# A change to a kernel

A Trainium2 kernel in raw Bass. Each change is traced through the code before it is run; then its result is given, and at the end why.

## The inputs

The reference program's inputs, by name, type and shape:

~~~text
x: float32 [12500, 128]
src: int32 [200000]
dst: int32 [200000]
edge_attr_4: float32 [200000, 4]
edge_weight: float32 [200000]
node_vec1: float32 [12500, 1]
L0_gnn_sc_ws: float32 [32, 32]
L0_gnn_sc_wv: float32 [32, 32]
L0_gnn_lin1_ws: float32 [32, 32]
L0_gnn_lin1_wv: float32 [32, 32]
L0_gnn_fc_w1: float32 [8, 64]
L0_gnn_fc_w2: float32 [64, 64]
L0_gnn_fc_w3: float32 [64, 128]
L0_gnn_lin2_ws: float32 [64, 32]
L0_gnn_lin2_wv: float32 [64, 32]
L0_gnn_alpha_w: float32 [64, 1]
~~~

## The kernel

This version passes the check below. Parts that the changes do not touch are left out, as marked.

~~~python
from contextlib import ExitStack
import numpy as np
import concourse.bass as bass
from concourse import mybir
F32 = mybir.dt.float32
I32 = mybir.dt.int32
ALU = mybir.AluOpType
ACT = mybir.ActivationFunctionType
AX_X = mybir.AxisListType.X
P = 128
NODES, DIM = 12500, 128
EDGES = 200000
MUL, RBF, HID = 32, 8, 64
CUTOFF = 6.0
EPS = 1e-5
TILES = 6
GROUP = TILES * P
SLOTS = 4
QUAD = SLOTS * GROUP
ITERS = EDGES // QUAD
assert EDGES - ITERS * QUAD <= GROUP
HALF = QUAD // 2
SEGS = 16
SEG = QUAD // SEGS
UNIT = 2 * SEG
UNITS = HALF // UNIT
EDGES_PAD = (ITERS + 2) * QUAD
DCOLS = EDGES_PAD // P
GROUPS = (ITERS + 1) * SLOTS
OFFSET = [(u % 2) * HALF + (u // 2) * GROUP for u in range(SLOTS)]
NO_NODE = 1 << 20
NBLK = -(-NODES // P)
NB = 4
STEPS = NBLK // NB
REST = NBLK - STEPS * NB
REST_ROWS = [min(P, NODES - (STEPS * NB + j) * P) for j in range(REST)]
MSG = 8 * MUL
COLS = MSG + 1
TINY = 2e-5
FAR = 65536.0
ROUND = 1.5 * 2 ** 23
TURN = float(np.nextafter(np.float32(2 * np.pi), np.float32(0)))
# ... lines 43 to 45 left out
def gnn_kernel(nc, x, src, dst, sh, dist, node_vec, sc_ws, sc_wv, lin1_ws, lin1_wv,
               fc_w1, fc_w2, fc_w3, lin2_ws, lin2_wv, alpha_w, out):
    lin_table = nc.dram_tensor("lin_table", [NODES, DIM], F32, kind="Internal").ap()
    sc_table = nc.dram_tensor("sc_table", [NODES, DIM], F32, kind="Internal").ap()
    a_table = nc.dram_tensor("a_table", [EDGES_PAD], F32, kind="Internal").ap()
    q_table = nc.dram_tensor("q_table", [EDGES_PAD], F32, kind="Internal").ap()
    key_table = nc.dram_tensor("key_table", [GROUPS * GROUP], F32, kind="Internal").ap()
# ... lines 53 to 55 left out
        lo = (STEPS * NB + j) * P
        return table[lo:lo + REST_ROWS[j], :]
    def group_blocks():
        return [(b, min(P, GROUPS - b * P)) for b in range(-(-GROUPS // P))]
    GB = len(group_blocks())
    def edges(i, u):
        return bass.ds(i * QUAD + OFFSET[u], GROUP)
    with ExitStack() as top:
        def sb(name, shape, dt=F32, ctx=top):
            return ctx.enter_context(nc.sbuf_tensor(name, shape, dt))
        agg = sb("agg", [P, (NBLK + 1) * COLS])
        ident = sb("ident", [P, P])
# ... lines 68 to 78 left out
        win_lo = sb("win_lo", [P, GB])
# ... lines 80 to 86 left out
        with ExitStack() as st:
            def s1(name, shape, dt=F32):
                return sb(name, shape, dt, st)
            def sem(name):
                return st.enter_context(nc.semaphore(name))
            XB, OB = 6, 3
            xq = s1("xq", [P, XB, NB, DIM])
            bn = s1("bn", [P, XB, NB, 6])
            mean_var = s1("mean_var", [P, XB, NB, 2])
            eps = s1("eps", [P, 1])
            std = s1("std", [P, XB, NB])
            rstd = s1("rstd", [P, XB, NB])
            shift = s1("shift", [P, XB, NB])
# ... lines 100 to 131 left out
            psT = st.enter_context(nc.psum_tensor("psT", [P, 2, NB * P], F32))
            psN = st.enter_context(nc.psum_tensor("psN", [P, 2, NB, 2 * DIM], F32))
            psW = st.enter_context(nc.psum_tensor("psW", [P, 512], F32))
            psA = st.enter_context(nc.psum_tensor("psA", [P, 512], F32))
# ... lines 136 to 139 left out
            w_nodes_in, w_edges_in, a_out, q_out, wv_landed, first_src = sem("w_nodes_in"), sem("w_edges_in"), sem("a_out"), sem("q_out"), sem("wv_landed"), sem("first_src")
            zeroed, shaped, iotas, ones_set = sem("zeroed"), sem("shaped"), sem("iotas"), sem("ones_set")
# ... lines 142 to 144 left out
            attr_turned, attr_ready = sem("attr_turned"), sem("attr_ready")
            const_step, win_step, spread, span_row = sem("const_step"), sem("win_step"), sem("spread"), sem("span_row")
            abs_ready, dist_step, cos_ready = sem("abs_ready"), sem("dist_step"), sem("cos_ready")
            agg_zero, diag_ready, w_sc_in, w_sc_done, eps_set, dst_real = (
                sem("agg_zero"), sem("diag_ready"), sem("w_sc_in"), sem("w_sc_done"), sem("eps_set"), sem("dst_real"))
            UNROLL = XB
            LOOPS = (STEPS - UNROLL) // UNROLL
            PEELED = LOOPS * UNROLL
            with nc.Block() as block:
                @block.sync
                def _(sp):
                    def load_x(t, j):
# ... lines 157 to 167 left out
                    for b, n in group_blocks():
                        sp.dma_start(dst_i[0:n, b, :], dst[b * P * GROUP:(b * P + n) * GROUP].rearrange("(g e) -> g e", e=GROUP)).then_inc(dst_in[b], 16)
                    sp.wait_ge(zeroed, 1)
                    sp.dma_start(attr_raw[0:NBLK - 1, :], node_vec[0:(NBLK - 1) * P, :].rearrange("(b p) o -> b (p o)", p=P)).then_inc(attr_in, 16)
                    sp.dma_start(attr_raw[NBLK - 1:NBLK, 0:NODES - (NBLK - 1) * P],
                                 node_vec[(NBLK - 1) * P:, :].rearrange("(b p) o -> b (p o)", b=1)).then_inc(attr_in, 16)
                    sp.dma_start(d_in[:], dist.rearrange("(p c) -> p c", p=P)).then_inc(dist_in, 16)
                    for j in range(XB):
                        load_x(0, j)
                    for half in range(2):
                        rows = slice(half * HID, (half + 1) * HID)
                        sp.dma_start(wv_in[rows, :], lin2_wv).then_inc(wv_landed, 16)
                    sp.wait_ge(dist_step, 1)
                    sp.dma_start(a_table.rearrange("(p c) -> p c", p=P), a_all[:]).then_inc(a_out, 16)
                    sp.wait_ge(zeroed, 7)
                    for s in range(SEGS):
                        half, q = s // (SEGS // 2), s % (SEGS // 2)
# ... lines 185 to 222 left out
                def _(pool):
                    pool.memset(attr_raw[:], 0.0).then_inc(zeroed, 1)
                    pool.memset(w_nodes[:], 0.0).then_inc(zeroed, 1)
                    pool.memset(w_sc[:], 0.0).then_inc(zeroed, 1)
                    pool.memset(ident[:], 0.0).then_inc(zeroed, 1)
                    pool.memset(w1[:], 0.0).then_inc(zeroed, 1)
                    pool.memset(w2[:], 0.0).then_inc(zeroed, 1)
                    pool.memset(w_lin2[:], 0.0).then_inc(zeroed, 1)
                    pool.memset(eps[:], EPS).then_inc(eps_set, 1)
                    pool.memset(ones[:], 1.0).then_inc(ones_set, 1)
                    pool.memset(sel_one[:], 1.0).then_inc(ones_set, 1)
                    pool.memset(least[:], 0.0).then_inc(ones_set, 1)
                    pool.memset(span[:], 0.0).then_inc(ones_set, 1)
                    pool.wait_ge(zeroed, 4)
                    pool.affine_select(out=ident[:], in_=ident[:], compare_op=ALU.not_equal, fill=1.0, base=0,
                                       pattern=[[-1, P]], channel_multiplier=1).then_inc(shaped, 1)
                    pool.iota(iota_i[:], pattern=[[1, P]], base=1, channel_multiplier=0).then_inc(iotas, 1)
                    pool.iota(part_i[:], pattern=[[0, 1]], base=0, channel_multiplier=1).then_inc(iotas, 1)
                    pool.iota(freq_i[:], pattern=[[0, SEGS], [1, RBF]], base=1, channel_multiplier=0).then_inc(iotas, 1)
                    pool.wait_ge(ones_set, 2)
                    pool.affine_select(out=sel_one[:], in_=sel_one[:], compare_op=ALU.is_ge, fill=0.0, base=0,
                                       pattern=[[1, P]], channel_multiplier=-RBF).then_inc(shaped, 1)
                    pool.wait_ge(shaped, 2)
                    pool.affine_select(out=sel_one[:], in_=sel_one[:], compare_op=ALU.is_ge, fill=0.0, base=RBF - 1,
                                       pattern=[[-1, P]], channel_multiplier=RBF).then_inc(shaped, 1)
                    pool.memset(agg[:], 0.0).then_inc(agg_zero, 1)
                    def normalize(t, j, blocks=NB):
                        n, b = t * UNROLL + j, j % 2
                        pool.wait_ge(shift_ready, n + 1)
                        at_least(pool, transposed, n - 1)
                        pool.nop(nofuse=True)
                        for k in range(blocks):
                            last = pool.tensor_scalar(h[:, b, k, :], xq[:, j % XB, k, :], rstd[:, j % XB, k:k + 1], shift[:, j % XB, k:k + 1],
                                                      ALU.mult, ALU.add)
                        last.then_inc(h_ready, 1)
                    for j in range(UNROLL):
                        normalize(0, j)
                        if j == 1:
                            pool.wait_ge(dist_step, 2)
                            pool.tensor_scalar(d_abs[:], turns[:], 1.0, ROUND, ALU.mult, ALU.add).then_inc(dist_step, 1)
                        if j == 2:
                            pool.wait_ge(dist_step, 3)
                            pool.tensor_scalar(d_abs[:], d_abs[:], 1.0, -ROUND, ALU.mult, ALU.add).then_inc(dist_step, 1)
                        if j == 3:
                            pool.wait_ge(dist_step, 4)
                            pool.tensor_tensor(turns[:], d_abs[:], turns[:], ALU.subtract).then_inc(dist_step, 1)
                    with pool.Fori(1, LOOPS) as t:
                        for j in range(UNROLL):
                            normalize(t, j)
                    for n in range(PEELED, STEPS + 1):
                        normalize(n // UNROLL, n % UNROLL, NB if n < STEPS else REST)
                        if n == PEELED:
                            pool.wait_ge(cos_ready, 1)
                            pool.tensor_scalar(turns[:], turns[:], 0.5, 0.5, ALU.mult, ALU.add).then_inc(dist_step, 1)
                    pool.wait_ge(dist_step, 8)
                    pool.dma_start(q_table.rearrange("(p c) -> p c", p=P), turns[:]).then_inc(q_out, 16)
                @block.scalar
                def _(act):
                    def sqrt(t, j):
                        n, b = t * UNROLL + j, j % XB
                        act.wait_ge(aggr_done, n * NB + NB)
                        at_least(act, rstd_ready, n - XB + 1)
                        act.activation(std[:, b, :], mean_var[:, b, :, 1], ACT.Sqrt, bias=eps[:, 0:1]).then_inc(std_ready, 1)
                    def copy_hT(t, j, blocks=NB):
                        n, b = t * UNROLL + j, j % 2
# ... lines 288 to 299 left out
                    def step(t, j):
                        n = t * UNROLL + j
                        ahead = not isinstance(n, int)
                        if ahead or n + 3 <= STEPS:
                            sqrt(t, j + 3)
                        if ahead or n + 1 <= STEPS:
                            copy_hT(t, j + 1, NB if ahead or n + 1 < STEPS else REST)
                        evacuate(t, j, NB if ahead or n < STEPS else REST)
                    for b, n in group_blocks():
                        act.wait_ge(dst_in[b], 16)
                        act.activation(dst_f[0:n, b, :], dst_i[0:n, b, :], ACT.Copy).then_inc(dst_real, 1)
                    act.wait_ge(dist_in, 16)
                    act.activation(d_abs[:], d_in[:], ACT.Abs).then_inc(abs_ready, 1)
                    act.wait_ge(zeroed, 3)
                    for w, ws, wv, landed in ((w_nodes, lin1_ws, lin1_wv, w_nodes_in), (w_sc, sc_ws, sc_wv, w_sc_in)):
                        act.dma_start(w[0:MUL, 0:MUL], ws).then_inc(landed, 16)
                        for m in range(3):
                            lo = (m + 1) * MUL
                            act.dma_start(w[MUL + m:DIM:3, lo:lo + MUL], wv).then_inc(landed, 16)
                    act.wait_ge(eps_set, 1)
                    sqrt(0, 0)
                    sqrt(0, 1)
                    sqrt(0, 2)
                    copy_hT(0, 0)
                    act.wait_ge(attr_ready, 2)
                    for j in range(UNROLL):
                        step(0, j)
                    act.wait_ge(dist_step, 5)
                    act.activation(turns[:], turns[:], ACT.Sin, scale=-TURN).then_inc(cos_ready, 1)
                    with act.Fori(1, LOOPS) as t:
                        for j in range(UNROLL):
                            step(t, j)
# ... lines 332 to 334 left out
                def _(pe):
                    def turn(t, j, blocks=NB):
                        n, b = t * UNROLL + j, j % 2
                        pe.wait_ge(h_ready, n + 1)
                        at_least(pe, hT_ready, n - 1)
                        for k in range(blocks):
                            last = pe.transpose(psT[:, b, k * P:(k + 1) * P], h[:, b, k, :], ident[:])
                        last.then_inc(transposed, 1)
                    def product(t, j, blocks=NB):
                        n, b = t * UNROLL + j, j % 2
                        pe.wait_ge(hT_ready, n + 1)
                        at_least(pe, evacuated, n - 1)
                        for k in range(blocks):
                            last = pe.matmul(psN[:, b, k, :], hT[:, b, k * P:(k + 1) * P], w_nodes[:], start=True, stop=True)
                        last.then_inc(nodes_done, 1)
                    pe.wait_ge(shaped, 1)
                    pe.wait_ge(attr_in, 32)
                    pe.transpose(psA[:, 0:NBLK], attr_raw[:], ident[0:NBLK, 0:NBLK]).then_inc(attr_turned, 1)
                    pe.wait_ge(ones_set, 1)
                    pe.wait_ge(diag_ready, GB)
                    for b, n in group_blocks():
                        last = pe.matmul(psW[:, b * P:b * P + n], ones[0:n, :], base_diag[0:n, b, 0:n], start=True, stop=True)
                    last.then_inc(spread, 1)
                    pe.wait_ge(win_step, 7 * GB + 1)
                    pe.wait_ge(attr_ready, 2)
                    pe.matmul(psA[0:1, 0:P], widest[:], ident[:], start=True, stop=True).then_inc(span_row, 1)
                    turn(0, 0)
                    pe.wait_ge(w_nodes_in, 16 * 4)
                    pe.wait_ge(w_sc_done, 2)
                    for j in range(UNROLL):
                        turn(0, j + 1)
                        product(0, j)
                    with pe.Fori(1, LOOPS) as t:
                        for j in range(UNROLL):
                            turn(t, j + 1)
                            product(t, j)
                    for n in range(PEELED, STEPS + 1):
                        if n < STEPS:
                            turn(n // UNROLL, n % UNROLL + 1, NB if n + 1 < STEPS else REST)
                        product(n // UNROLL, n % UNROLL, NB if n < STEPS else REST)
                @block.vector
                def _(dve):
# ... lines 377 to 389 left out
                    def stats(t, j, blocks=NB):
                        n, b = t * UNROLL + j, j % XB
                        landed = 16 * (t + j // XB + 1)
                        dve.wait_ge(x_in[j % XB], landed if blocks == NB else landed - 16 + 16 * REST)
                        for k in range(NB):
                            dve.bn_stats(bn[:, b, k, :], xq[:, j % XB, k, :]).then_inc(bn_done, 1)
                        dve.wait_ge(bn_done, n * NB + NB)
                        dve.nop(nofuse=True)
                        for k in range(NB):
                            dve.bn_aggr(mean_var[:, b, k, :], bn[:, b, k, :]).then_inc(aggr_done, 1)
                    def scales(t, j):
                        n, b = t * UNROLL + j, j % XB
                        dve.wait_ge(std_ready, n + 1)
                        at_least(dve, h_ready, n - XB + 1)
                        dve.reciprocal(rstd[:, b, :], std[:, b, :]).then_inc(rstd_ready, 1)
                        dve.wait_ge(rstd_ready, n + 1)
                        dve.scalar_tensor_tensor(out=shift[:, b, :], in0=mean_var[:, b, :, 0], scalar=-1.0, in1=rstd[:, b, :],
                                                 op0=ALU.mult, op1=ALU.mult).then_inc(shift_ready, 1)
                    def step(t, j):
                        n = t * UNROLL + j
                        ahead = not isinstance(n, int)
                        if ahead or n + 1 <= STEPS:
                            scales(t, j + 1)
                        if ahead or n + 4 <= STEPS:
                            stats(t, j + 4, NB if ahead or n + 4 < STEPS else REST)
                    win = 0
                    dve.wait_ge(ones_set, 4)
                    for b, n in group_blocks():
                        dve.wait_ge(dst_real, b + 1)
                        dve.tensor_scalar(dst_i[0:n, b, :], dst_i[0:n, b, :], P - 1, None, ALU.bitwise_and).then_inc(win_step, 1)
                        dve.tensor_reduce(least[0:n, b:b + 1], dst_f[0:n, b, :], AX_X, ALU.min).then_inc(win_step, 1)
                        dve.scalar_tensor_tensor(out=row1[0:n, b, :], in0=dst_f[0:n, b, :], scalar=float(NODES), in1=dst_f[0:n, b, :],
                                                 op0=ALU.is_lt, op1=ALU.mult).then_inc(win_step, 1)
                        dve.wait_ge(win_step, win + 3)
                        dve.tensor_reduce(most[0:n, b:b + 1], row1[0:n, b, :], AX_X, ALU.max).then_inc(win_step, 1)
                        dve.wait_ge(win_step, win + 4)
                        dve.tensor_scalar(row1[0:n, b, :], dst_i[0:n, b, :], 1.0, None, ALU.add).then_inc(win_step, 1)
                        dve.tensor_scalar(least[0:n, b:b + 1], least[0:n, b:b + 1], float(NODES - 1), None, ALU.min).then_inc(win_step, 1)
                        dve.wait_ge(win_step, win + 6)
                        dve.tensor_tensor(span[0:n, b:b + 1], most[0:n, b:b + 1], least[0:n, b:b + 1], ALU.subtract).then_inc(win_step, 1)
                        dve.tensor_scalar(base_diag[0:n, b, :], ident[0:n, :], least[0:n, b:b + 1], None, ALU.mult).then_inc(diag_ready, 1)
                        win += 7
                    dve.wait_ge(win_step, win)
                    dve.tensor_reduce(widest[:], span[:], AX_X, ALU.max).then_inc(win_step, 1)
                    dve.tensor_scalar(win_lo[:], least[:], float(-P), None, ALU.add).then_inc(win_step, 1)
                    dve.wait_ge(attr_turned, 1)
                    dve.tensor_scalar(attr_lin[:], psA[:, 0:NBLK], float(MUL ** -0.5), None, ALU.mult).then_inc(attr_ready, 1)
                    dve.tensor_scalar(attr_lin2[:], psA[:, 0:NBLK], float((2 * MUL) ** -0.5), None, ALU.mult).then_inc(attr_ready, 1)
                    dve.wait_ge(abs_ready, 1)
                    dve.tensor_scalar(a_all[:], d_abs[:], TINY, FAR, ALU.max, ALU.min).then_inc(dist_step, 1)
                    dve.wait_ge(dist_step, 1)
                    dve.tensor_scalar(turns[:], a_all[:], 1.0 / (2 * CUTOFF), 0.25, ALU.mult, ALU.add).then_inc(dist_step, 1)
                    stats(0, 0)
                    stats(0, 1)
                    stats(0, 2)
                    scales(0, 0)
                    def by_m(t):
                        return t.rearrange("p (c m) -> p m c", m=3)
                    dve.wait_ge(w_sc_in, 16 * 4)
                    dve.tensor_copy(w_nodes[:, DIM:DIM + MUL], w_sc[:, 0:MUL]).then_inc(w_sc_done, 1)
                    dve.tensor_copy(by_m(w_nodes[:, DIM + MUL:]), w_sc[:, MUL:].rearrange("p (m c) -> p m c", m=3)).then_inc(w_sc_done, 1)
                    dve.wait_ge(wv_landed, 16 * 2)
                    for c, half, m in ((0, 1, 0), (1, 0, 1), (1, 1, 2)):
                        rows = slice(half * HID, (half + 1) * HID)
                        dve.tensor_copy(by_m(w_lin2[rows, c, MUL:DIM])[:, m, :], wv_in[rows, :]).then_inc(w_sc_done, 1)
                    stats(0, 3)
                    def reciprocal(part, parts=4):
                        cols = slice(part * DCOLS // parts, (part + 1) * DCOLS // parts)
                        dve.reciprocal(a_all[:, cols], a_all[:, cols]).then_inc(recip_ready, 1)
                    def places():
                        dve.wait_ge(spread, 1)
                        dve.tensor_copy(base_i[:], psW[:, 0:GROUPS]).then_inc(win_step, 1)
                        dve.wait_ge(win_step, win + 3)
                        dve.tensor_scalar(off_i[:], base_i[:], P - 1, None, ALU.bitwise_and).then_inc(win_step, 1)
                        dve.tensor_scalar(blk0_i[:], base_i[0:1, :], 7, None, ALU.logical_shift_right).then_inc(win_step, 1)
                        dve.wait_ge(win_step, win + 4)
                        dve.tensor_copy(at_hi[:], off_i[:]).then_inc(win_step, 1)
                        dve.wait_ge(win_step, win + 6)
                        dve.tensor_scalar(at_lo[:], at_hi[:], part_f[:, 0:1], None, ALU.is_le).then_inc(win_step, 1)
                        dve.tensor_scalar(at_hi[:], at_hi[:], part_f[:, 0:1], None, ALU.is_gt).then_inc(win_step, 1)
                        dve.tensor_scalar(blk_f[:], blk0_i[:], -1.0, None, ALU.add).then_inc(win_step, 1)
                        dve.wait_ge(span_row, 1)
                        dve.tensor_reduce(span_max[:], psA[0:1, 0:P], AX_X, ALU.max).then_inc(win_step, 1)
                        dve.wait_ge(win_step, win + 10)
                        dve.tensor_copy(span_i[:], span_max[:]).then_inc(win_step, 1)
                        dve.wait_ge(win_step, win + 11)
                        dve.tensor_scalar(more_i[:], span_i[:], 7, None, ALU.logical_shift_right).then_inc(win_step, 1)
                        dve.wait_ge(win_step, win + 12)
                        dve.tensor_scalar(passes_i[:], more_i[:], 1.0, None, ALU.add).then_inc(win_step, 1)
                    for j in range(UNROLL):
                        step(0, j)
                        if j == 0:
                            dve.wait_ge(a_out, 16)
                            reciprocal(0)
                        if j == 3:
                            reciprocal(1)
                    with dve.Fori(1, LOOPS) as t:
                        for j in range(UNROLL):
                            step(t, j)
                    for n in range(PEELED, STEPS + 1):
                        step(n // UNROLL, n % UNROLL)
                        if n == PEELED:
                            reciprocal(2)
                        if n == PEELED + 1:
                            places()
                        if n == PEELED + 2:
                            reciprocal(3)
                        if n == PEELED + 4:
                            dve.wait_ge(dist_step, 6)
                            dve.scalar_tensor_tensor(out=turns[:], in0=d_in[:], scalar=CUTOFF, in1=turns[:],
                                                     op0=ALU.is_le, op1=ALU.mult).then_inc(dist_step, 1)
                            dve.wait_ge(dist_step, 7)
                            dve.wait_ge(recip_ready, 4)
                            dve.tensor_tensor(turns[:], turns[:], a_all[:], ALU.mult).then_inc(dist_step, 1)
                    dve.wait_ge(w_edges_in, 16 * (SEGS + 6))
                    dve.wait_ge(const_step, 7)
                    dve.tensor_scalar(w1[:], w1[:], row_scale[:, 0:1], float(CUTOFF / np.pi), ALU.mult, ALU.mult).then_inc(const_step, 1)
                    dve.tensor_scalar(w3[:], w3[:], float(HID ** -0.5), None, ALU.mult).then_inc(const_step, 1)
        passes = nc.values_load(passes_i[0:1, 0:1], min_val=1, max_val=NBLK)
        with ExitStack() as st:
# ... lines 510 to 512 left out
            def sem(name):
                sems.append(st.enter_context(nc.semaphore(name)))
                return sems[-1]
# ... lines 516 to 533 left out
            ps_rbf = st.enter_context(nc.psum_tensor("ps_rbf", [P, 2, 256], F32))
            ps_h1 = st.enter_context(nc.psum_tensor("ps_h1", [P, 2, 512], F32))
            ps_h2 = st.enter_context(nc.psum_tensor("ps_h2", [P, 2, 512], F32))
            ps_w = st.enter_context(nc.psum_tensor("ps_w", [P, 8 * P], F32))
            ps_agg = st.enter_context(nc.psum_tensor("ps_agg", [P, 512], F32))
# ... lines 539 to 572 left out
                    def _(sp):
                        def load_src(i, u):
                            sp.dma_start(src_ix[:, u, :], src[edges(i, u)].rearrange("(p j) -> p j", j=TILES)).then_inc(src_in[u], 16)
                        def load_harm(i, u):
                            sp.dma_start(harm[:, u], sh[edges(i, u), :].rearrange("(p j) m -> p j m", j=TILES)).then_inc(harm_in[u], 16)
                        def load_key(i, u):
                            sp.dma_start(key[:, u, :], key_table[edges(i, u)].rearrange("(p j) -> p j", j=TILES)).then_inc(key_in[u], 16)
                        def load_aq(i):
                            for k, table in enumerate((a_table, q_table)):
                                sp.dma_start(aq[:, k, :], table[bass.ds(i * QUAD, QUAD)].rearrange("(s c) -> s c", s=SEGS)).then_inc(aq_in, 16)
                        load_aq(0)
                        for u in range(SLOTS):
                            load_harm(0, u)
                        for b, n in group_blocks():
                            sp.wait_ge(key_step, 3 + 2 * (b + 1))
                            sp.dma_start(key_table[b * P * GROUP:(b * P + n) * GROUP].rearrange("(g e) -> g e", e=GROUP),
                                         key_all[0:n, b, :]).then_inc(key_out, 16)
                        sp.wait_ge(key_out, 16 * GB)
                        for u in range(SLOTS):
                            load_key(0, u)
                        sp.wait_ge(rbf_spread, 1)
                        load_aq(1)
                        with sp.Fori(0, ITERS) as i:
                            for u in range(SLOTS):
                                sp.wait_ge(gathered[u], 16 * TILES * (i + 1))
                                load_src(i + 1, u)
                                if u == 1:
                                    sp.wait_ge(rbf_spread, i + 2)
                                    load_aq(i + 2)
                                sp.wait_ge(msg_ready, i * SLOTS + u + 1)
                                load_key(i + 1, u)
                                load_harm(i + 1, u)
                        sp.wait_ge(gathered[0], 16 * TILES * (ITERS + 1))
                        for u in range(SLOTS):
                            sp.wait_ge(src_in[u], 16 * ITERS)
                            load_src(0, u)
                        sp.wait_ge(aq_in, 32 * (ITERS + 2))
                        for u in range(SLOTS):
                            sp.wait_ge(src_in[u], 16 * (ITERS + 1))
                            sp.wait_ge(key_in[u], 16 * (ITERS + 1))
                            sp.wait_ge(harm_in[u], 16 * (ITERS + 1))
                    @block.gpsimd
                    def _(pool):
                        def gather(i, u, first=False):
                            if not first:
                                pool.wait_ge(src_in[u], 16 * i)
                                pool.wait_ge(w_s_ready, i * SLOTS + u - SLOTS + 1)
                                pool.nop(nofuse=True)
                            for j in range(TILES):
                                pool.indirect_dma_start(
                                    lin_g[:, u, j, :], None, lin_table,
                                    bass.IndirectOffsetOnAxis(ap=src_ix[:, u, j:j + 1], axis=0)).then_inc(gathered[u], 16)
                        for u in range(SLOTS):
                            gather(0, u, first=True)
                        with pool.Fori(1, ITERS) as i:
                            for u in range(SLOTS):
                                gather(i, u)
                        gather(ITERS, 0)
# ... lines 631 to 838 left out
        with ExitStack() as st:
            def s3(name, shape, dt=F32):
                return sb(name, shape, dt, st)
            def sem(name):
                return st.enter_context(nc.semaphore(name))
            IN = 4
# ... lines 845 to 856 left out
            ps_aT = st.enter_context(nc.psum_tensor("ps_aT", [P, 2, 2, NB * P], F32))
            ps_l2 = st.enter_context(nc.psum_tensor("ps_l2", [P, 2, NB, 256], F32))
# ... lines 859 to 864 left out
            PRE = IN
            LOOPS = (STEPS - 3 - PRE) // IN
            AFTER = PRE + IN * LOOPS
# ... lines 868 to 888 left out
                def _(sp):
                    def load(n, i):
                        if blocks_of(n) == NB:
                            sp.dma_start(x3[:, i], node_rows(x, n)).then_inc(in3[i], 16)
                            sp.dma_start(sc3[:, i], node_rows(sc_table, n)).then_inc(in3[i], 16)
                        else:
                            for r in range(REST):
                                sp.dma_start(x3[0:REST_ROWS[r], i, r], rest_rows(x, r)).then_inc(in3[i], 16)
                                sp.dma_start(sc3[0:REST_ROWS[r], i, r], rest_rows(sc_table, r)).then_inc(in3[i], 16)
                    def body(n, i):
                        b = i % 2
                        sp.wait_ge(new_ready, n + 1)
                        if blocks_of(n) == NB:
                            sp.dma_start(node_rows(out, n), new[:, b]).then_inc(out3[b], 16)
                        else:
                            for r in range(REST):
                                sp.dma_start(rest_rows(out, r), new[0:REST_ROWS[r], b, r]).then_inc(out3[b], 16)
                        if within(n + IN):
                            load(n + IN, i)
                    for i in range(IN):
                        load(i, i)
                    steps(sp, body)
                    for b in range(2):
                        whole = len(range(b, STEPS, 2))
                        sp.wait_ge(out3[b], 16 * (whole + (REST if b == STEPS % 2 else 0)))
                @block.vector
                def _(dve):
                    def update(n, i):
                        if not within(n):
                            return
                        k, b = blocks_of(n), i % 2
                        dve.wait_ge(alpha_ready, n + 1)
                        dve.tensor_tensor(gain[:, b, 0:k], alpha[:, b, 0:k], scale[:, bass.ds(n * NB, k)], ALU.mult).then_inc(gain_ready, 1)
                        dve.wait_ge(in3[i], loads(n, i))
                        at_least(dve, new_ready, n - 1)
                        dve.wait_ge(gain_ready, n + 1)
                        for j in range(k):
                            last = dve.scalar_tensor_tensor(out=layer[:, b, j, :], in0=ps_l2[:, b, j, 0:DIM], scalar=gain[:, b, j:j + 1],
                                                            in1=sc3[:, i, j, :], op0=ALU.mult, op1=ALU.add)
                        last.then_inc(layer_ready, 1)
                    def copy_low(n, b):
                        if not within(n):
                            return
                        k = blocks_of(n)
                        dve.wait_ge(aT_done, n + 1)
                        at_least(dve, l2_done, n - 1)
                        dve.tensor_copy(aggT[:, b, 0, 0:k * P], ps_aT[:, b, 0, 0:k * P]).then_inc(aT_lo, 1)
                    def body(n, i):
                        k, b = blocks_of(n), i % 2
                        copy_low(n + 1, 1 - b)
                        update(n - 1, (i - 1) % IN)
                        dve.wait_ge(l2_done, n + 1)
                        at_least(dve, alpha_ready, n - 1)
                        dve.tensor_tensor(pre[:, b, 0:k], ps_l2[:, b, 0:k, DIM], scale[:, bass.ds(n * NB, k)], ALU.mult).then_inc(pre_ready, 1)
                    counts = agg[:, 0:NBLK * COLS].rearrange("p (b c) -> p b c", c=COLS)[:, :, MSG]
                    dve.tensor_scalar(count[:], counts, 1.0, None, ALU.max).then_inc(count_ready, 1)
                    dve.wait_ge(count_ready, 1)
                    dve.reciprocal(inv[:], count[:]).then_inc(inv_ready, 1)
                    dve.wait_ge(inv_ready, 1)
                    dve.tensor_tensor(scale[:], inv[:], attr_lin2[:], ALU.mult).then_inc(scale_ready, 1)
                    dve.wait_ge(scale_ready, 1)
                    copy_low(0, 0)
                    steps(dve, body)
                    update(STEPS, STEPS % IN)
                @block.scalar
                def _(act):
                    def copy_sums(n, b):
                        if not within(n):
                            return
                        k = blocks_of(n)
                        at_least(act, aT_done, n - 1)
                        act.activation(sums[:, b, 0:k, :], agg_step(n)[:, :, 0:MSG], ACT.Copy).then_inc(sums_copied, 1)
                    def copy_high(n, b):
                        if not within(n):
                            return
                        k = blocks_of(n)
                        act.wait_ge(aT_done, n + 1)
                        at_least(act, l2_done, n - 1)
                        act.activation(aggT[:, b, 1, 0:k * P], ps_aT[:, b, 1, 0:k * P], ACT.Copy).then_inc(aT_hi, 1)
                    def body(n, i):
                        k, b = blocks_of(n), i % 2
                        copy_high(n + 1, 1 - b)
                        copy_sums(n + 3, 1 - b)
                        act.wait_ge(pre_ready, n + 1)
                        at_least(act, gain_ready, n - 1)
                        act.activation(alpha[:, b, 0:k], pre[:, b, 0:k], ACT.Tanh).then_inc(alpha_ready, 1)
                    copy_sums(0, 0)
                    copy_sums(1, 1)
                    copy_high(0, 0)
                    copy_sums(2, 0)
                    steps(act, body)
                @block.tensor
                def _(pe):
                    def turn(n, b):
                        if not within(n):
                            return
                        pe.wait_ge(sums_copied, n + 1)
                        at_least(pe, aT_lo, n - 1)
                        at_least(pe, aT_hi, n - 1)
                        for j in range(blocks_of(n)):
                            for c in range(2):
                                last = pe.transpose(ps_aT[:, b, c, j * P:(j + 1) * P], sums[:, b, j, c * P:(c + 1) * P], ident[:])
                        last.then_inc(aT_done, 1)
                    def body(n, i):
                        b = i % 2
                        pe.wait_ge(aT_lo, n + 1)
                        pe.wait_ge(aT_hi, n + 1)
                        at_least(pe, layer_ready, n - 1)
                        for j in range(blocks_of(n)):
                            cols = slice(j * P, (j + 1) * P)
                            for c in range(2):
                                last = pe.matmul(ps_l2[:, b, j, 0:DIM + 1], aggT[:, b, c, cols], w_lin2[:, c, :], start=(c == 0), stop=(c == 1))
                        last.then_inc(l2_done, 1)
                        turn(n + 2, b)
                    turn(0, 0)
                    turn(1, 1)
                    steps(pe, body)
                @block.gpsimd
                def _(pool):
                    def body(n, i):
                        k, b = blocks_of(n), i % 2
                        pool.wait_ge(layer_ready, n + 1)
                        at_least(pool, out3[b], n // 2 * 16 if isinstance(n, int) else (n - b) * 8)
                        pool.tensor_tensor(new[:, b, 0:k], layer[:, b, 0:k], x3[:, i, 0:k], ALU.add).then_inc(new_ready, 1)
                    steps(pool, body)
def kernel(x, src, dst, edge_attr_4, edge_weight, node_vec1, L0_gnn_sc_ws, L0_gnn_sc_wv, L0_gnn_lin1_ws, L0_gnn_lin1_wv,
# ... lines 1015 to 1029 left out
    for name, a in inputs.items():
        arrays[f"in_{name}"] = np.ascontiguousarray(a)
        args.append(nc.dram_tensor(f"in_{name}", arrays[f"in_{name}"].shape, mybir.dt.from_np(arrays[f"in_{name}"].dtype),
                                   kind="ExternalInput").ap())
    args.append(nc.dram_tensor("out_dram", (NODES, DIM), F32, kind="ExternalOutput").ap())
# ... lines 1035 to 1037 left out
~~~

## The check

Each version is built for the chip and then run in the instruction-level simulator with its race detector on. The run must end, and the outputs must be finite and agree with the reference within bounds. A version can fail by a data race, a semaphore race, a deadlock, NaN or inf, wrong values, a read of memory that it has not written, or a refusal by the build. The simulator fills memory that was never written with NaN and refuses most reads of bytes that still belong to an earlier tile.

## Change 1, to the kernel above

~~~diff
--- before.py
+++ after.py
@@ -93,6 +93,7 @@
             xq = s1("xq", [P, XB, NB, DIM])
             bn = s1("bn", [P, XB, NB, 6])
             mean_var = s1("mean_var", [P, XB, NB, 2])
+            zero = s1("zero", [P, 1])
             eps = s1("eps", [P, 1])
             std = s1("std", [P, XB, NB])
             rstd = s1("rstd", [P, XB, NB])
@@ -145,11 +146,16 @@
             attr_turned, attr_ready = sem("attr_turned"), sem("attr_ready")
             const_step, win_step, spread, span_row = sem("const_step"), sem("win_step"), sem("spread"), sem("span_row")
             abs_ready, dist_step, cos_ready = sem("abs_ready"), sem("dist_step"), sem("cos_ready")
-            agg_zero, diag_ready, w_sc_in, w_sc_done, eps_set, dst_real = (
-                sem("agg_zero"), sem("diag_ready"), sem("w_sc_in"), sem("w_sc_done"), sem("eps_set"), sem("dst_real"))
+            agg_zero, diag_ready, w_sc_in, w_sc_done, zero_set, dst_real = (
+                sem("agg_zero"), sem("diag_ready"), sem("w_sc_in"), sem("w_sc_done"), sem("zero_set"), sem("dst_real"))
             UNROLL = XB
+            AGG = (NBLK + 1) * COLS
+            ZERO_ACT = AGG // 8
+            ZERO_FIRST = AGG // 2
             LOOPS = (STEPS - UNROLL) // UNROLL
             PEELED = LOOPS * UNROLL
+            RECIP = DCOLS // (PEELED - UNROLL)
+            assert RECIP * (PEELED - UNROLL) == DCOLS
             with nc.Block() as block:
                 @block.sync
                 def _(sp):
@@ -174,6 +180,12 @@
                     sp.dma_start(d_in[:], dist.rearrange("(p c) -> p c", p=P)).then_inc(dist_in, 16)
                     for j in range(XB):
                         load_x(0, j)
+                    sp.wait_ge(zeroed, 3)
+                    for w, ws, wv, landed in ((w_nodes, lin1_ws, lin1_wv, w_nodes_in), (w_sc, sc_ws, sc_wv, w_sc_in)):
+                        sp.dma_start(w[0:MUL, 0:MUL], ws).then_inc(landed, 16)
+                        for m in range(3):
+                            lo = (m + 1) * MUL
+                            sp.dma_start(w[MUL + m:DIM:3, lo:lo + MUL], wv).then_inc(landed, 16)
                     for half in range(2):
                         rows = slice(half * HID, (half + 1) * HID)
                         sp.dma_start(wv_in[rows, :], lin2_wv).then_inc(wv_landed, 16)
@@ -228,7 +240,8 @@
                     pool.memset(w1[:], 0.0).then_inc(zeroed, 1)
                     pool.memset(w2[:], 0.0).then_inc(zeroed, 1)
                     pool.memset(w_lin2[:], 0.0).then_inc(zeroed, 1)
-                    pool.memset(eps[:], EPS).then_inc(eps_set, 1)
+                    pool.memset(zero[:], 0.0).then_inc(zero_set, 1)
+                    pool.memset(eps[:], EPS).then_inc(zero_set, 1)
                     pool.memset(ones[:], 1.0).then_inc(ones_set, 1)
                     pool.memset(sel_one[:], 1.0).then_inc(ones_set, 1)
                     pool.memset(least[:], 0.0).then_inc(ones_set, 1)
@@ -245,7 +258,7 @@
                     pool.wait_ge(shaped, 2)
                     pool.affine_select(out=sel_one[:], in_=sel_one[:], compare_op=ALU.is_ge, fill=0.0, base=RBF - 1,
                                        pattern=[[-1, P]], channel_multiplier=RBF).then_inc(shaped, 1)
-                    pool.memset(agg[:], 0.0).then_inc(agg_zero, 1)
+                    pool.memset(agg[:, ZERO_ACT:ZERO_FIRST], 0.0).then_inc(agg_zero, 1)
                     def normalize(t, j, blocks=NB):
                         n, b = t * UNROLL + j, j % 2
                         pool.wait_ge(shift_ready, n + 1)
@@ -257,24 +270,14 @@
                         last.then_inc(h_ready, 1)
                     for j in range(UNROLL):
                         normalize(0, j)
-                        if j == 1:
-                            pool.wait_ge(dist_step, 2)
-                            pool.tensor_scalar(d_abs[:], turns[:], 1.0, ROUND, ALU.mult, ALU.add).then_inc(dist_step, 1)
-                        if j == 2:
-                            pool.wait_ge(dist_step, 3)
-                            pool.tensor_scalar(d_abs[:], d_abs[:], 1.0, -ROUND, ALU.mult, ALU.add).then_inc(dist_step, 1)
-                        if j == 3:
-                            pool.wait_ge(dist_step, 4)
-                            pool.tensor_tensor(turns[:], d_abs[:], turns[:], ALU.subtract).then_inc(dist_step, 1)
+                        lo, hi = (ZERO_FIRST + (AGG - ZERO_FIRST) * k // UNROLL for k in (j, j + 1))
+                        pool.memset(agg[:, lo:hi], 0.0).then_inc(agg_zero, 1)
                     with pool.Fori(1, LOOPS) as t:
                         for j in range(UNROLL):
                             normalize(t, j)
                     for n in range(PEELED, STEPS + 1):
                         normalize(n // UNROLL, n % UNROLL, NB if n < STEPS else REST)
-                        if n == PEELED:
-                            pool.wait_ge(cos_ready, 1)
-                            pool.tensor_scalar(turns[:], turns[:], 0.5, 0.5, ALU.mult, ALU.add).then_inc(dist_step, 1)
-                    pool.wait_ge(dist_step, 8)
+                    pool.wait_ge(dist_step, 7)
                     pool.dma_start(q_table.rearrange("(p c) -> p c", p=P), turns[:]).then_inc(q_out, 16)
                 @block.scalar
                 def _(act):
@@ -308,24 +311,18 @@
                     for b, n in group_blocks():
                         act.wait_ge(dst_in[b], 16)
                         act.activation(dst_f[0:n, b, :], dst_i[0:n, b, :], ACT.Copy).then_inc(dst_real, 1)
+                    act.wait_ge(zero_set, 2)
+                    act.activation(agg[:, 0:ZERO_ACT], zero[:].to_broadcast([P, ZERO_ACT]), ACT.Copy).then_inc(agg_zero, 1)
                     act.wait_ge(dist_in, 16)
                     act.activation(d_abs[:], d_in[:], ACT.Abs).then_inc(abs_ready, 1)
-                    act.wait_ge(zeroed, 3)
-                    for w, ws, wv, landed in ((w_nodes, lin1_ws, lin1_wv, w_nodes_in), (w_sc, sc_ws, sc_wv, w_sc_in)):
-                        act.dma_start(w[0:MUL, 0:MUL], ws).then_inc(landed, 16)
-                        for m in range(3):
-                            lo = (m + 1) * MUL
-                            act.dma_start(w[MUL + m:DIM:3, lo:lo + MUL], wv).then_inc(landed, 16)
-                    act.wait_ge(eps_set, 1)
-                    sqrt(0, 0)
-                    sqrt(0, 1)
-                    sqrt(0, 2)
+                    act.wait_ge(dist_step, 4)
+                    act.activation(turns[:], turns[:], ACT.Sin, scale=-TURN).then_inc(cos_ready, 1)
+                    for j in range(3):
+                        sqrt(0, j)
                     copy_hT(0, 0)
                     act.wait_ge(attr_ready, 2)
                     for j in range(UNROLL):
                         step(0, j)
-                    act.wait_ge(dist_step, 5)
-                    act.activation(turns[:], turns[:], ACT.Sin, scale=-TURN).then_inc(cos_ready, 1)
                     with act.Fori(1, LOOPS) as t:
                         for j in range(UNROLL):
                             step(t, j)
@@ -347,23 +344,26 @@
                         for k in range(blocks):
                             last = pe.matmul(psN[:, b, k, :], hT[:, b, k * P:(k + 1) * P], w_nodes[:], start=True, stop=True)
                         last.then_inc(nodes_done, 1)
+                    def spread_windows():
+                        pe.wait_ge(ones_set, 1)
+                        pe.wait_ge(diag_ready, GB)
+                        for b, n in group_blocks():
+                            last = pe.matmul(psW[:, b * P:b * P + n], ones[0:n, :], base_diag[0:n, b, 0:n], start=True, stop=True)
+                        last.then_inc(spread, 1)
+                        pe.wait_ge(win_step, 7 * GB + 1)
+                        pe.wait_ge(attr_ready, 2)
+                        pe.matmul(psA[0:1, 0:P], widest[:], ident[:], start=True, stop=True).then_inc(span_row, 1)
                     pe.wait_ge(shaped, 1)
                     pe.wait_ge(attr_in, 32)
                     pe.transpose(psA[:, 0:NBLK], attr_raw[:], ident[0:NBLK, 0:NBLK]).then_inc(attr_turned, 1)
-                    pe.wait_ge(ones_set, 1)
-                    pe.wait_ge(diag_ready, GB)
-                    for b, n in group_blocks():
-                        last = pe.matmul(psW[:, b * P:b * P + n], ones[0:n, :], base_diag[0:n, b, 0:n], start=True, stop=True)
-                    last.then_inc(spread, 1)
-                    pe.wait_ge(win_step, 7 * GB + 1)
-                    pe.wait_ge(attr_ready, 2)
-                    pe.matmul(psA[0:1, 0:P], widest[:], ident[:], start=True, stop=True).then_inc(span_row, 1)
                     turn(0, 0)
                     pe.wait_ge(w_nodes_in, 16 * 4)
                     pe.wait_ge(w_sc_done, 2)
                     for j in range(UNROLL):
                         turn(0, j + 1)
                         product(0, j)
+                        if j == 2:
+                            spread_windows()
                     with pe.Fori(1, LOOPS) as t:
                         for j in range(UNROLL):
                             turn(t, j + 1)
@@ -412,9 +412,8 @@
                             scales(t, j + 1)
                         if ahead or n + 4 <= STEPS:
                             stats(t, j + 4, NB if ahead or n + 4 < STEPS else REST)
-                    win = 0
-                    dve.wait_ge(ones_set, 4)
-                    for b, n in group_blocks():
+                    def windows(b):
+                        n, win = group_blocks()[b][1], 7 * b
                         dve.wait_ge(dst_real, b + 1)
                         dve.tensor_scalar(dst_i[0:n, b, :], dst_i[0:n, b, :], P - 1, None, ALU.bitwise_and).then_inc(win_step, 1)
                         dve.tensor_reduce(least[0:n, b:b + 1], dst_f[0:n, b, :], AX_X, ALU.min).then_inc(win_step, 1)
@@ -428,20 +427,31 @@
                         dve.wait_ge(win_step, win + 6)
                         dve.tensor_tensor(span[0:n, b:b + 1], most[0:n, b:b + 1], least[0:n, b:b + 1], ALU.subtract).then_inc(win_step, 1)
                         dve.tensor_scalar(base_diag[0:n, b, :], ident[0:n, :], least[0:n, b:b + 1], None, ALU.mult).then_inc(diag_ready, 1)
-                        win += 7
-                    dve.wait_ge(win_step, win)
-                    dve.tensor_reduce(widest[:], span[:], AX_X, ALU.max).then_inc(win_step, 1)
-                    dve.tensor_scalar(win_lo[:], least[:], float(-P), None, ALU.add).then_inc(win_step, 1)
+                    def widest_span():
+                        win = 7 * GB
+                        dve.wait_ge(win_step, win)
+                        dve.tensor_reduce(widest[:], span[:], AX_X, ALU.max).then_inc(win_step, 1)
+                        dve.tensor_scalar(win_lo[:], least[:], float(-P), None, ALU.add).then_inc(win_step, 1)
+                    def angles():
+                        dve.wait_ge(abs_ready, 1)
+                        dve.tensor_scalar(a_all[:], d_abs[:], TINY, FAR, ALU.max, ALU.min).then_inc(dist_step, 1)
+                        dve.wait_ge(dist_step, 1)
+                        dve.tensor_scalar(turns[:], a_all[:], 1.0 / (2 * CUTOFF), 0.25, ALU.mult, ALU.add).then_inc(dist_step, 1)
+                        dve.wait_ge(dist_step, 2)
+                        dve.tensor_scalar(d_abs[:], turns[:], ROUND, None, ALU.add).then_inc(dist_step, 1)
+                        dve.wait_ge(dist_step, 3)
+                        dve.scalar_tensor_tensor(out=turns[:], in0=d_abs[:], scalar=ROUND, in1=turns[:],
+                                                 op0=ALU.subtract, op1=ALU.subtract).then_inc(dist_step, 1)
+                    dve.wait_ge(ones_set, 4)
+                    windows(0)
                     dve.wait_ge(attr_turned, 1)
                     dve.tensor_scalar(attr_lin[:], psA[:, 0:NBLK], float(MUL ** -0.5), None, ALU.mult).then_inc(attr_ready, 1)
                     dve.tensor_scalar(attr_lin2[:], psA[:, 0:NBLK], float((2 * MUL) ** -0.5), None, ALU.mult).then_inc(attr_ready, 1)
-                    dve.wait_ge(abs_ready, 1)
-                    dve.tensor_scalar(a_all[:], d_abs[:], TINY, FAR, ALU.max, ALU.min).then_inc(dist_step, 1)
-                    dve.wait_ge(dist_step, 1)
-                    dve.tensor_scalar(turns[:], a_all[:], 1.0 / (2 * CUTOFF), 0.25, ALU.mult, ALU.add).then_inc(dist_step, 1)
                     stats(0, 0)
                     stats(0, 1)
+                    angles()
                     stats(0, 2)
+                    stats(0, 3)
                     scales(0, 0)
                     def by_m(t):
                         return t.rearrange("p (c m) -> p m c", m=3)
@@ -452,11 +462,8 @@
                     for c, half, m in ((0, 1, 0), (1, 0, 1), (1, 1, 2)):
                         rows = slice(half * HID, (half + 1) * HID)
                         dve.tensor_copy(by_m(w_lin2[rows, c, MUL:DIM])[:, m, :], wv_in[rows, :]).then_inc(w_sc_done, 1)
-                    stats(0, 3)
-                    def reciprocal(part, parts=4):
-                        cols = slice(part * DCOLS // parts, (part + 1) * DCOLS // parts)
-                        dve.reciprocal(a_all[:, cols], a_all[:, cols]).then_inc(recip_ready, 1)
                     def places():
+                        win = 7 * GB
                         dve.wait_ge(spread, 1)
                         dve.tensor_copy(base_i[:], psW[:, 0:GROUPS]).then_inc(win_step, 1)
                         dve.wait_ge(win_step, win + 3)
@@ -476,30 +483,29 @@
                         dve.tensor_scalar(more_i[:], span_i[:], 7, None, ALU.logical_shift_right).then_inc(win_step, 1)
                         dve.wait_ge(win_step, win + 12)
                         dve.tensor_scalar(passes_i[:], more_i[:], 1.0, None, ALU.add).then_inc(win_step, 1)
+                    between = (lambda: windows(1), lambda: windows(2), widest_span, places)
                     for j in range(UNROLL):
                         step(0, j)
-                        if j == 0:
-                            dve.wait_ge(a_out, 16)
-                            reciprocal(0)
-                        if j == 3:
-                            reciprocal(1)
+                        if j < len(between):
+                            between[j]()
+                    dve.wait_ge(a_out, 16)
                     with dve.Fori(1, LOOPS) as t:
                         for j in range(UNROLL):
                             step(t, j)
+                            cols = bass.ds((t * UNROLL + (j - UNROLL)) * RECIP, RECIP)
+                            dve.reciprocal(a_all[:, cols], a_all[:, cols]).then_inc(recip_ready, 1)
                     for n in range(PEELED, STEPS + 1):
                         step(n // UNROLL, n % UNROLL)
                         if n == PEELED:
-                            reciprocal(2)
+                            dve.wait_ge(cos_ready, 1)
+                            dve.tensor_scalar(turns[:], turns[:], 0.5, 0.5, ALU.mult, ALU.add).then_inc(dist_step, 1)
                         if n == PEELED + 1:
-                            places()
-                        if n == PEELED + 2:
-                            reciprocal(3)
-                        if n == PEELED + 4:
-                            dve.wait_ge(dist_step, 6)
+                            dve.wait_ge(dist_step, 5)
                             dve.scalar_tensor_tensor(out=turns[:], in0=d_in[:], scalar=CUTOFF, in1=turns[:],
                                                      op0=ALU.is_le, op1=ALU.mult).then_inc(dist_step, 1)
-                            dve.wait_ge(dist_step, 7)
-                            dve.wait_ge(recip_ready, 4)
+                        if n == PEELED + 3:
+                            dve.wait_ge(dist_step, 6)
+                            dve.wait_ge(recip_ready, PEELED - UNROLL)
                             dve.tensor_tensor(turns[:], turns[:], a_all[:], ALU.mult).then_inc(dist_step, 1)
                     dve.wait_ge(w_edges_in, 16 * (SEGS + 6))
                     dve.wait_ge(const_step, 7)
~~~

### Trace

**Step 1. Hunks.**
- H1: adds SBUF `zero` [P,1].
- H2: `eps_set` becomes `zero_set`; adds `AGG`, `ZERO_ACT`, `ZERO_FIRST`, `RECIP` and an assert.
- H3: sync now issues the eight `w_nodes`/`w_sc` DMAs, after `zeroed` 3.
- H4: pool memsets `zero` and `eps`, both on `zero_set`.
- H5: pool's first `agg` memset covers `ZERO_ACT:ZERO_FIRST` only.
- H6: pool loses its `turns`/`d_abs` work, memsets six chunks of `agg`, and waits `dist_step` 7 before `q_table`.
- H7: scalar zeroes `agg[:, 0:ZERO_ACT]`, loses its DMAs, and runs Sin before `sqrt(0, 0)` on `dist_step` 4.
- H8: PE's `psW`/`psA` window matmuls move after `product(0, 2)`.
- H9 to H11: vector splits the window code into `windows(b)`, `widest_span` and `places`, adds `angles`, and moves `stats(0,3)`.
- H12: between-work in the first six steps, `reciprocal` inside the loop in `RECIP` columns, and the `turns` tail moved to vector.

**Step 2. Constants.** NBLK = 98, STEPS = 24, REST = 2. LOOPS = 18 // 6 = 3, PEELED = 18. `Fori(1, LOOPS)` runs t = 1, 2, so n = 6..17, since the peel starts at 18. ITERS = 65, EDGES_PAD = 67 * 3072 = 205824, DCOLS = 1608. RECIP = 1608 // 12 = 134 and 134 * 12 = 1608, so the assert holds. GROUPS = 264, GB = 3 (128, 128, 8 rows). `windows(0)` and `between` name blocks 0, 1, 2, which matches GB.

**Step 3. Is all of `agg` zeroed?** AGG = 99 * 257 = 25443, ZERO_ACT = 3180, ZERO_FIRST = 12721. Scalar writes 0..3180, pool 3180..12721. The chunks start at 12721 + 12722k // 6, from 12721 (k = 0) to 25443 (k = 6), with shared ends. The regions are disjoint and complete. `agg_zero` reaches 8, from two engines. No printed line waits on it, and the accumulation comes in a later block, as before.

**Step 4. Is scalar's source legal and written?** `zero[:].to_broadcast([P, ZERO_ACT])` is an fp32 SBUF read with a free step of 0, copied to fp32 SBUF; 3180 elements is below the engine's 64K free-dimension limit. `act.wait_ge(zero_set, 2)` needs both pool memsets, so it also covers `eps` for the later Sqrt. The growth is 4 bytes of data per partition; the total cannot be formed.

**Step 5. Weight DMAs.** Sync waits `zeroed` 3, so `w_nodes` and `w_sc` have been memset. Each semaphore gets 4 * 16 = 64, and vector and PE wait for 64. Does vector's copy into `w_nodes[:, DIM:]` race the pool memset? It follows `w_sc_in` 64, whose DMAs followed `zeroed` 3. Its `w_lin2` copies follow `ones_set` 4, posted by pool memsets issued after the seventh; GpSimd has a strict queue, but the Trainium skill says cores do not barrier each other between instructions (GPSIMD Engine Reference). Completion of the later memset still requires every core to finish its share, and each core takes instructions in order, so the earlier memset is complete.

**Step 6. `dist_step`.** All increments now come from vector: `a_all` 1, `turns` 2, `d_abs` 3, `turns` 4, then 5, 6, 7. In `angles`, each dependent instruction has a wait: 1 before reading `a_all`, 2 before reading `turns` into `d_abs`, 3 before the subtraction. The Trainium skill says VectorE's drain does not make a same-engine read after write safe (VectorE: DVE Perf Modes), so these waits are needed, and they are present. Overwriting `d_abs` at 3 follows its read, closed by the wait for 1. Scalar waits 4, rewrites `turns` and posts `cos_ready`. Vector waits that at n = 18, 5 at n = 19, 6 at n = 21. Pool sends at 7. No count is off.

**Step 7. Arithmetic.** Old: round(turns) - turns through two ROUND operations. New: store turns + ROUND in fp32, then (d_abs - ROUND) - turns. This is the same value, in [-0.5, 0.5]. ROUND is exact in fp32. Sin and its scale are unchanged.

**Step 8. Reciprocals.** Start = (6t + j - 6) * 134. First trip t=1, j=0: 0..134. Middle t=2, j=0: 804..938. Last t=2, j=5: 1474..1608. Twelve increments meet `recip_ready` 12. Is `a_all` still being read by the DMA? `dve.wait_ge(a_out, 16)` stands before the loop; sync sent it on `dist_step` 1. The `turns` read of `a_all` completed by the wait on `dist_step` 2. A dynamic slice on vector also occurs in `scale[:, bass.ds(n * NB, k)]`.

**Step 9. `win_step`.** Blocks give 7, 14, 21, with waits `win + 3`, `+4`, `+6` from win = 7b. `widest_span` waits 21, then gives 22 and 23. `places` has win = 21: `base_i` gives 24 and the wait is 24. `off_i` 25 and `blk0_i` 26; the wait for 25 covers `off_i`. `at_hi` 27, wait 27; `at_lo` 28, `at_hi` 29, `blk_f` 30, `span_max` 31, wait 31, `span_i` 32, wait 32, `more_i` 33, wait 33. Each matches. The only increments are vector's.

**Step 10. Does `windows(0)` read `ident` unshaped?** The printed waits are `ones_set` 4 and `dst_real`. Vector's opening lines are left out, and the first block's place in the stream has not moved, so nothing printed decides against it.

**Step 11. Deadlock at the start?** Scalar: three `dst_f` copies, `agg`, `abs_ready`, then waits `dist_step` 4. Vector before that: `windows(0)` (`dst_real` 1), `attr_turned` (PE's first transpose), `stats(0,0)` and `(0,1)` (loads issued early), `angles` (`abs_ready`). None needs Sqrt. Sync's wait on `dist_step` 1 comes after the x and weight DMAs, and vector reaches it before waiting `w_sc_in`. No cycle.

**Step 12. Deadlock at the PE detour?** PE holds after `turn(0,3)` and `product(0,2)` until `diag_ready` 3 and `win_step` 22. Vector reaches the last of these after `step(0,2)`: `scales(0,3)` needs `std_ready` 4, given by scalar's `step(0,0)`; `stats(0,6)` needs the second load of slot 0. The sync lines for that are left out, yet normalisation 0 and even evacuations 0 to 2 are reachable with PE held: `copy_hT(0,3)` needs only `turn(0,3)` and `product(0,1)`, and `sqrt(0,5)` needs `stats(0,5)` from vector's `step(0,1)`. Before `places`, `scales(0,4)` needs `std_ready` 5 from scalar's `step(0,1)`, whose predecessor evacuates product 0. `places` waits `spread` and `span_row`; PE supplies both after 22. The circle does not form.

**Step 13. PSUM and buffer reuse.** `psT` 2 banks, `psN` 4, `psW` 1, `psA` 1: eight. The matmul into `psA` waits `attr_ready` 2, so vector's reads are over; `places` reads on `spread` and `span_row`. `stats(0,3)` before `scales(0,0)` uses slot 3 against slot 0, and `stats(0,6)` reuses slot 0 after `scales(0,0)` and `sqrt(0,0)`. Scalar read `dst_i` before each `dst_real`, which guards the in-place mask. The final mask reads `d_in`, ordered through `dist_in` and `abs_ready`.

**Step 14. Weighing.** No fault was reached. The riskiest new accesses are the in-place reciprocals over `a_all`, closed by `dve.wait_ge(a_out, 16)` and `recip_ready` 12, and the PE detour, closed by the order in `between`. The remaining doubt sits in left-out sync lines and the builder's treatment of the broadcast source. The forecast is a pass.

Verdict before the run: it passes the check (chance of passing: 88 in 100).

### Result

The version passed the check.

## Why change 1 passed

A near version failed with a data race:

~~~text
RaceCondition: Single-core race (core 0)
READ(turns) without proper synchronization with prior op WRITE(turns) which is Pool instruction #108, but this READ is only synchronized with Pool instructions through #99.
Prior Instruction I-458 :  PL TensorScalarPtr wait:S[cos_ready]>=1 out=[dt.float32@turns_set:[[1608, 128], [1, 1608]]] in=[dt.float32@turns_set:[[1608, 128], [1, 1608]], 0.5, 0.5] op0=AluOpType.mult reverse0=False op1=AluOpType.add reverse1=False apply_transpose=False is_tensor_scalar_addr=False is_scalar_tensor_tensor=False is_tensor_tensor_scan=False negate_second_output=False  update:S[dist_step]++1
[cut]
~~~

From that version to this one:

~~~diff
--- before.py
+++ after.py
@@ -278,7 +278,4 @@
                     for n in range(PEELED, STEPS + 1):
                         normalize(n // UNROLL, n % UNROLL, NB if n < STEPS else REST)
-                        if n == PEELED:
-                            pool.wait_ge(cos_ready, 1)
-                            pool.tensor_scalar(turns[:], turns[:], 0.5, 0.5, ALU.mult, ALU.add).then_inc(dist_step, 1)
                     pool.wait_ge(dist_step, 7)
                     pool.dma_start(q_table.rearrange("(p c) -> p c", p=P), turns[:]).then_inc(q_out, 16)
~~~

The place where the near version broke is the moved `turns` tail. In this version vector alone waits `dve.wait_ge(cos_ready, 1)`, applies `0.5, 0.5` and posts `dist_step` 5. It then waits 5 before the mask, 6 before the product, and Pool sends `turns` only after `pool.wait_ge(dist_step, 7)`. One engine posts every `dist_step` value, so each value names one finished write.

The near version kept Pool's copy: `pool.wait_ge(cos_ready, 1)` and the same `tensor_scalar` on `turns`, also incrementing `dist_step`. Both engines then start from the same `cos_ready`, rewrite `turns` in place, and both increment `dist_step`. A wait for 5 can be met by vector's own increment while Pool's write is open. The message names Pool's write I-458 (Pool #108) and says the READ is synchronized with Pool only through #99.

The reader is cut from the message. It is likely one of vector's operations on `turns`. Even in a lucky order the affine step would be applied twice and the count would run to 8 (not run).

The deciding rule is in the message: a read must be synchronized with the other engine's prior write. The code shows that vector's waits for 5 and 6 on this count do not do so when Pool raises it too, since vector's own increments can meet them.

On a chip. No chip run of this version is shown, and a pass in the simulator leaves that open.

The trace in hindsight. The forecast was right. Step 6 decided it: "All increments now come from vector", with values 1 to 7 and the matching waits. Step 14 ranked the reciprocals and the PE detour as riskiest, while the near version broke in the `turns` chain.

Step 12 is false where it says "PE supplies both after 22". `spread` is posted before `pe.wait_ge(win_step, 7 * GB + 1)` and needs `diag_ready` 3, not 22; only `span_row` comes after that wait. Its conclusion stands.

Step 12 also rests on the left-out `copy_hT`, evacuation and reload lines, and step 10 on vector's left-out opening. The pass settles for the simulator the doubts about the broadcast source, the `ident` read and the detour.

To carry over. When in-place work on a buffer moves from one engine to another, check that the old engine's copy and its increment are gone, and recount every wait on the shared semaphore by which engine raises each value.
